# A change to a kernel

A Trainium2 kernel in Tile for eight cores. Each change is traced through the code before it is run; then its result is given, and at the end why.

## The inputs

From the reference program:

~~~python
kernel_name = 'mk_xattn_ffn_d1_seqx_r4_17b2b6'
~~~

The reference program's inputs, by name, type and shape, before any split over the cores:

~~~text
x: bfloat16 [1, 2048, 256]
ctx_1024: bfloat16 [1, 1601, 256]
L0_xattn_w1: bfloat16 [256, 1024]
L0_xattn_b1: bfloat16 [1024]
L0_xattn_w2: bfloat16 [1024, 256]
L0_xattn_b2: bfloat16 [256]
L0_xattn_g1: bfloat16 [256]
L0_xattn_beta1: bfloat16 [256]
L0_xattn_g2: bfloat16 [256]
L0_xattn_beta2: bfloat16 [256]
L0_xattn_g3: bfloat16 [256]
L0_xattn_beta3: bfloat16 [256]
L0_ffn_wg: bfloat16 [8, 256]
L0_ffn_w1: bfloat16 [8, 512, 256]
L0_ffn_w3: bfloat16 [8, 512, 256]
L0_ffn_w2: bfloat16 [8, 256, 512]
~~~

## The kernel

This version passes the check below.

~~~python
import numpy as np
import ml_dtypes
import concourse.bass as bass
import concourse.tile as tile
from concourse import mybir
BF = mybir.dt.bfloat16
F32 = mybir.dt.float32
ACTF = mybir.ActivationFunctionType
ALU = mybir.AluOpType
AX = mybir.AxisListType
EPS = 1e-5
NEG = -30000.0
def input_shard_spec():
    return {}
def kernel(tc: tile.TileContext, ins: dict, outs: list) -> None:
    nc = tc.nc
    out = outs[0]
    x = ins["x"][0, :, :]
    ctx = ins["ctx_1024"][0, :, :]
    P = 128
    D = 256
    NC = 13
    C = 64
    pq_ = np.arange(128)[:, None] - np.arange(128)[None, :]
    incl = np.where(pq_ <= 0, 0.0, NEG)
    excl = np.where(pq_ < 0, 0.0, NEG)
    mask_d = nc.inline_tensor(np.concatenate([incl] * 8 + [excl] * 7, axis=1).astype(ml_dtypes.bfloat16), name="causal")
    identf_d = nc.inline_tensor(np.eye(128).astype(np.float32), name="identity32")
    rank_d = nc.inline_tensor(np.concatenate([(pq_ <= 0) * 1.0, 128 * np.eye(128), np.tile(np.arange(129, 257), (128, 1))], axis=1).astype(ml_dtypes.bfloat16), name="ranks")
    ident_d = nc.inline_tensor(np.eye(128).astype(ml_dtypes.bfloat16), name="identity")
    pid_s = nc.sync.partition_id()
    from contextlib import ExitStack
    es = ExitStack()
    with es:
        const = es.enter_context(tc.tile_pool(name="const", bufs=1))
        work = es.enter_context(tc.tile_pool(name="work", bufs=3))
        small = es.enter_context(tc.tile_pool(name="small", bufs=6))
        psS = es.enter_context(tc.tile_pool(name="psS", bufs=6, space=bass.MemoryType.PSUM))
        psO = es.enter_context(tc.tile_pool(name="psO", bufs=1, space=bass.MemoryType.PSUM))
        nc.scalar.preload_act_table_set("natural_log_exp_and_others")
        es.enter_context(tc.manual_schedule(engines={mybir.EngineType.SP}))
        xq = const.tile([P, 2, D], BF, name="xq")
        nc.sync.dma_start(
            out=xq[:],
            in_=x.rearrange("(t p c) d -> p t c d", c=8, p=P)[:, :, bass.ds(pid_s, 1), :].rearrange("p t c d -> p t (c d)"),
        )
        ident = const.tile([P, P], BF, name="ident")
        nc.scalar.dma_start(out=ident[:], in_=ident_d[:, :])
        cv = const.tile([P, NC, D + 2], BF, name="cv")
        nc.sync.dma_start(out=cv[:, 0:4, 0:D], in_=ctx[0:512, :].rearrange("(j p) d -> p j d", p=P))
        nc.sync.dma_start(out=cv[:, 4:12, 0:D], in_=ctx[512:1536, :].rearrange("(j p) d -> p j d", p=P))
        nc.sync.dma_start(out=cv[0:65, 12, 0:D], in_=ctx[1536:1601, :])
        nc.sync.dma_start(out=cv[65:P, 12, 0:D], in_=ctx[0:63, :])
        mask = const.tile([P, 8 * P], BF, name="mask")
        nc.sync.dma_start(out=mask[:], in_=mask_d[:, bass.ds((7 - pid_s) * P, 8 * P)])
        vecs = const.tile([8, P], BF, name="vecs")
        for r, nme, n in ((0, "L0_xattn_g1", 2), (2, "L0_xattn_beta1", 2), (4, "L0_xattn_g2", 2), (6, "L0_xattn_beta2", 2)):
            nc.gpsimd.dma_start(out=vecs[r:r + n, :], in_=ins[nme][:].rearrange("(r p) -> r p", p=P))
        b1r = const.tile([8, P], BF, name="b1r")
        nc.gpsimd.dma_start(out=b1r[:], in_=ins["L0_xattn_b1"][:].rearrange("(r p) -> r p", p=P))
        wgn = const.tile([8, D], BF, name="wgn")
        nc.gpsimd.dma_start(out=wgn[:], in_=ins["L0_ffn_wg"][:, :])
        identf = const.tile([P, P], F32, name="identf")
        nc.gpsimd.dma_start(out=identf[:], in_=identf_d[:, :])
        rank = const.tile([P, 3 * P], BF, name="rank")
        nc.gpsimd.dma_start(out=rank[:], in_=rank_d[:, :])
        ones = const.tile([P, 512], BF, name="ones")
        nc.vector.memset(ones[:], 1.0)
        epst = const.tile([P, 1], F32, name="epst")
        nc.vector.memset(epst[:], EPS)
        mhalf = const.tile([P, 1], F32, name="mhalf")
        nc.vector.memset(mhalf[:], -0.5)
        warm = psO.tile([P, 512], F32, name="o0")
        for i in range(10):
            nc.tensor.matmul(warm[:], lhsT=ones[:, 0:P], rhs=ones[:], start=True, stop=True)
        msgv = const.tile([P, 2, D + 2], BF, name="msgv")
        nc.vector.memset(msgv[:, :, D:D + 2], 1.0)
        msgk = const.tile([P, 2, D], BF, name="msgk")
        yv = [const.tile([P, 8, D + 2], BF, name="yv%d" % t) for t in range(2)]
        yT = [const.tile([P, 8, D], BF, name="yT%d" % t) for t in range(2)]
        nc.vector.memset(cv[:, :, D:D + 1], 1.0)
        count = [0]
        class Unique:
            def tile(self, shape, dtype, name):
                count[0] += 1
                return const.tile(shape, dtype, name="%s_%d" % (name, count[0]))
        one = Unique()
        marks = []
        pows = []
        def after(inst):
            return tc.issue_after(inst.ins)
        def stats(src, n):
            mv = one.tile([P, n, 2], F32, name="mv%d" % n)
            for j in range(n):
                st = one.tile([P, 6], F32, name="bst")
                nc.vector.bn_stats(out=st[:], in_=src(j))
                aggr = nc.vector.bn_aggr(out=mv[:, j, :], in_=st[:])
                marks.append(aggr)
            rstd = one.tile([P, n, 1], F32, name="rstd%d" % n)
            nc.scalar.activation(rstd[:], mv[:, :, 1:2], ACTF.Ln, bias=epst[:])
            nc.scalar.activation(rstd[:], rstd[:], ACTF.Exp, scale=-0.5)
            return mv, rstd
        def normalize(dst, src, mv, rstd, j):
            return nc.vector.tensor_scalar(out=dst, in0=src, scalar1=mv[:, j, 0:1], scalar2=rstd[:, j, :], op0=ALU.subtract, op1=ALU.mult)
        yf = const.tile([P, 2, D], F32, name="yf")
        dl = const.tile([P, 2, D], BF, name="dl")
        sd = const.tile([P, 2, 1], F32, name="sd")
        junk = const.tile([P, D], BF, name="junk")
        def query(t):
            mv, rs = stats(lambda j: xq[:, t, :], 1)
            normalize(msgv[:, t, 0:D], xq[:, t, :], mv, rs, 0)
            pq = psO.tile([P, 2, P], BF, name="o%d" % t)
            for k in range(2):
                nc.tensor.transpose(pq[:, k, :], msgv[:, t, k * P:(k + 1) * P], ident[:])
            nc.vector.tensor_copy(msgk[:, t, :], pq[:].rearrange("p k q -> p (k q)"))
            return mv, rs
        def query_low(t, mv, rs):
            normalize(yf[:, t, :], xq[:, t, :], mv, rs, 0)
            nc.vector.tensor_sub(dl[:, t, :], yf[:, t, :], msgv[:, t, 0:D])
            nc.scalar.activation(junk[:], msgv[:, t, 0:D], ACTF.Square, scale=0.25, accum_out=sd[:, t, :])
        with tc.high_priority(5000):
            mv0, rs0 = query(0)
            with after(marks[-1]):
                mv1, rs1 = query(1)
        with tc.collective(replica_groups=[list(range(8))], shared_outs=[b[t][:] for b in (yT, yv) for t in range(2)], sems=4) as cc:
            moves = [(yT[0], msgk, 0), (yT[1], msgk, 1), (yv[0], msgv, 0), (yv[1], msgv, 1)]
            for sem, (dst, src, t) in zip(cc.sems, moves):
                cc.remote_dma_broadcast_einops(dst[:], src[:, t, :], remote_sem=sem, repeat="R p f -> S p R f")
            for sem, (dst, src, t) in zip(cc.sems, moves):
                cc.wait_inc(sem, 16, acquire=[dst[:]])
        query_low(0, mv0, rs0)
        query_low(1, mv1, rs1)
        w1t = const.tile([P, 8, 2, 512], BF, name="w1t")
        w3t = const.tile([P, 8, 2, 512], BF, name="w3t")
        w2t = const.tile([P, 8, 4, 256], BF, name="w2t")
        for e in range(8):
            if e == 1:
                rows = {}
                for nme in ("L0_xattn_g1", "L0_xattn_beta1", "L0_xattn_g2", "L0_xattn_beta2", "L0_xattn_b2", "L0_xattn_g3", "L0_xattn_beta3"):
                    tt = const.tile([P, D], BF, name="row_" + nme[9:])
                    nc.sync.dma_start(out=tt[:], in_=ins[nme][:][None, :].to_broadcast([P, D]))
                    rows[nme[9:]] = tt
                wf1 = const.tile([P, 2, 1024], BF, name="wf1")
                nc.sync.dma_start(out=wf1[:], in_=ins["L0_xattn_w1"][:, :].rearrange("(k p) f -> p k f", p=P))
                wf2 = const.tile([P, 8, D], BF, name="wf2")
                nc.sync.dma_start(out=wf2[:], in_=ins["L0_xattn_w2"][:, :].rearrange("(k p) d -> p k d", p=P))
            nc.sync.dma_start_transpose(out=w1t[:, e, :, :], in_=ins["L0_ffn_w1"][e, :, :])
            nc.sync.dma_start_transpose(out=w3t[:, e, :, :], in_=ins["L0_ffn_w3"][e, :, :])
            nc.sync.dma_start_transpose(out=w2t[:, e, :, :], in_=ins["L0_ffn_w2"][e, :, :])
        ct = const.tile([P, NC, 2, P], BF, name="ct")
        def ctx_keys():
            for b in range(0, NC, 3):
                n = min(3, NC - b)
                pc = psS.tile([P, 3, 2, P], BF, name="s")
                for j in range(n):
                    for k in range(2):
                        nc.tensor.transpose(pc[:, j, k, :], cv[:, b + j, k * P:(k + 1) * P], ident[:])
                nc.scalar.copy(ct[:, b:b + n, :, :], pc[:, 0:n, :, :])
        class Att:
            def __init__(self, t, qT, kT, vals, tiles, masked, own=None):
                self.t = t
                self.qT, self.kT, self.vals, self.tiles, self.masked, self.own = qT, kT, vals, tiles, masked, own
                first = len(tiles) - 4 * ((len(tiles) - 1) // 4) if len(tiles) % 4 == 0 else 4
                per = 4 if len(tiles) % 4 == 0 else 3
                self.banks = [tiles[:first]] + [tiles[i:i + per] for i in range(first, len(tiles), per)]
                self.S = []
                self.run = None
            def scores(self, which=None):
                for bk in self.banks if which is None else [self.banks[i] for i in which]:
                    s = psS.tile([P, 4, P], F32, name="s")
                    self.S.append(s)
                    first = True
                    jj0 = self.masked(bk[0][0])
                    if jj0 is not None:
                        nc.tensor.matmul(s[:].rearrange("p a b -> p (a b)"), lhsT=ident[:], rhs=mask[:, 128 * jj0:128 * jj0 + 512], start=True, stop=False)
                        first = False
                    for i, (j, w) in enumerate(bk):
                        for k in range(2):
                            nc.tensor.matmul(s[:, i, :], lhsT=self.kT(j, k), rhs=self.qT(k), start=first, stop=(i == len(bk) - 1 and k == 1))
                            first = False
                    n = len(bk)
                    if self.t == 1 and bk is self.banks[-1] and self.own is None:
                        self.fold()
                    elif self.t == 1:
                        cp = one.tile([P, 4, P], BF, name="cp")
                        nc.scalar.copy(cp[:, 0:n, :], s[:, 0:n, :])
                        if self.run is None:
                            self.run = cp
                        else:
                            nc.vector.tensor_max(self.run[:, 0:n, :], self.run[:, 0:n, :], cp[:, 0:n, :])
                        continue
                    mx = one.tile([P, P], BF, name="mx")
                    nc.vector.tensor_reduce(out=mx[:], in_=s[:, 0:n, :].rearrange("p k q -> p q k"), axis=AX.X, op=ALU.max)
                    if self.run is None:
                        self.run = mx
                    else:
                        r2 = one.tile([P, P], BF, name="run")
                        nc.vector.tensor_max(r2[:], self.run[:], mx[:])
                        self.run = r2
            def maxes(self):
                t = self.t
                if t == 1 and self.own is not None:
                    self.fold()
                self.top()
                return self.explode()
            def fold(self):
                h1 = one.tile([P, 2, P], BF, name="h1")
                nc.vector.tensor_max(h1[:], self.run[:, 0:2, :], self.run[:, 2:4, :])
                h2 = one.tile([P, P], BF, name="h2")
                nc.vector.tensor_max(h2[:], h1[:, 0, :], h1[:, 1, :])
                self.run = h2
            def top(self):
                t = self.t
                pm = psO.tile([P, P], BF, name="o%d" % t)
                self.pm_inst = nc.tensor.transpose(pm[:], self.run[:], ident[:])
                nm = one.tile([P, 1], F32, name="nm")
                nc.vector.tensor_reduce(out=nm[:], in_=pm[:], axis=AX.X, op=ALU.max, negate=True)
                dg = one.tile([P, P], BF, name="dg")
                self.dg_inst = nc.vector.tensor_scalar_mul(dg[:], ident[:], nm[:])
                self.nm, self.dg = nm, dg
            def explode(self):
                t, nm, dg = self.t, self.nm, self.dg
                if self.own is not None:
                    pd = one.tile([P, 1], F32, name="pd")
                    nb = one.tile([P, 1], F32, name="nmb")
                    nc.vector.tensor_scalar_mul(nb[:], nm[:], 1.0 / 16.0)
                    nc.scalar.activation(pd[:], self.own[0], ACTF.Exp, bias=nb[:])
                    dp = one.tile([P, P], BF, name="dp")
                    nc.vector.tensor_scalar_mul(dp[:], ident[:], pd[:])
                self.p = []
                for b, bk in enumerate(self.banks):
                    n = len(bk)
                    s = self.S[b]
                    nc.tensor.matmul(s[:, 0:n, :], lhsT=ones[:, 0:P], rhs=dg[:, None, :].to_broadcast([P, n, P]), start=False, stop=True, skip_group_check=True)
                    p = one.tile([P, 4, P], BF, name="p")
                    nc.scalar.activation(p[:, 0:n, :], s[:, 0:n, :], ACTF.Exp, scale=1.0 / 16.0)
                    self.p.append(p)
                O = psO.tile([P, 512], F32, name="o%d" % t)
                idx = 0
                last = len(self.tiles) - 1
                for b, bk in enumerate(self.banks):
                    for i, (j, w) in enumerate(bk):
                        nc.tensor.matmul(O[:, 0:D + 1], lhsT=self.p[b][0:w, i, :], rhs=self.vals(j)[0:w, 0:D + 1], start=(idx == 0), stop=(idx == last))
                        if idx == 0 and self.own is not None:
                            nc.tensor.matmul(O[:, 0:D], lhsT=dp[:], rhs=self.own[1], start=False, stop=False, skip_group_check=True)
                        idx += 1
                return O
        def keep_warm(t, n):
            w = psO.tile([P, 512], F32, name="o%d" % t)
            for i in range(n):
                nc.tensor.matmul(w[:, 0:D], lhsT=ident[:], rhs=ones[:, 0:D], start=True, stop=True)
        def residual(O, res):
            ri = one.tile([P, 1], F32, name="ri")
            nc.vector.reciprocal(ri[:], O[:, D:D + 1])
            r = one.tile([P, D], F32, name="r")
            nc.vector.scalar_tensor_tensor(out=r[:], in0=O[:, 0:D], scalar=ri[:], in1=res, op0=ALU.mult, op1=ALU.add)
            return r
        def moments(r):
            st = one.tile([P, 6], F32, name="bst")
            nc.vector.bn_stats(out=st[:], in_=r)
            mv = one.tile([P, 1, 2], F32, name="mvp")
            nc.vector.bn_aggr(out=mv[:, 0, :], in_=st[:])
            rs = one.tile([P, 1, 1], F32, name="rsp")
            ve = one.tile([P, 1], F32, name="ve")
            marks.append(nc.vector.tensor_scalar_add(ve[:], mv[:, 0, 1:2], EPS))
            pow_ = nc.gpsimd.tensor_tensor(out=rs[:, 0, :], in0=ve[:], in1=mhalf[:], op=ALU.pow)
            pows.append(pow_)
            return mv, rs
        def lnorm(r, name, pool=True, behind=None):
            mv, rs = moments(r[:]) if pool else stats(lambda j: r[:], 1)
            n = one.tile([P, D], F32, name=name)
            with after(behind) if behind else ExitStack():
                normalize(n[:], r[:], mv, rs, 0)
            return n
        def transposed(t, n, dst, scale, bias, dve=False):
            pt = psO.tile([P, 2, P], F32, name="o%d" % t)
            for k in range(2):
                transposed.last = nc.tensor.transpose(pt[:, k, :], n[:, k * P:(k + 1) * P], identf[:])
            for k in range(2):
                if scale is None:
                    nc.vector.tensor_copy(dst[:, k, :], pt[:, k, :])
                elif k == 0 or dve:
                    nc.vector.tensor_scalar(out=dst[:, k, :], in0=pt[:, k, :], scalar1=scale(k), scalar2=bias(k), op0=ALU.mult, op1=ALU.add)
                else:
                    nc.scalar.activation(dst[:, k, :], pt[:, k, :], ACTF.Identity, scale=scale(k), bias=bias(k))
        def self_att(t):
            tl = [(j, P) for j in range(8 * t + 8)]
            return Att(
                t, lambda k: msgk[:, t, k * P:(k + 1) * P],
                lambda j, k: yT[j // 8][:, j % 8, k * P:(k + 1) * P],
                lambda j: yv[j // 8][:, j % 8, :],
                tl, lambda j: j - 8 * t if j >= 8 * t else None, own=(sd[:, t, :], dl[:, t, :]))
        def ln1(t, O):
            r = residual(O, yf[:, t, :])
            if t == 0:
                keep_warm(t, 8)
            n1 = lnorm(r, "n1", t == 1)
            dst = one.tile([P, 2, P], BF, name="q2T")
            transposed(t, n1, dst, lambda k: cols[:, k:k + 1], lambda k: cols[:, 2 + k:3 + k], dve=(t == 1))
            y1 = one.tile([P, D], F32, name="y1")
            nc.gpsimd.tensor_mul(y1[:], n1[:], rows["g1"][:])
            nc.gpsimd.tensor_add(y1[:], y1[:], rows["beta1"][:])
            return dst, y1
        y2T = const.tile([P, 2, 2, P], BF, name="y2T")
        ctl = [(j, P) for j in range(12)] + [(12, 65)]
        def cross_att(t, q2T):
            return Att(
                t, lambda k: q2T[:, k, :],
                lambda j, k: ct[:, j, k, :],
                lambda j: cv[:, j, :], ctl, lambda j: None)
        def ln2(t, O, y1, then=None):
            r = residual(O, y1[:])
            n2 = lnorm(r, "n2", t == 1, then)
            transposed(t, n2, y2T[:, :, t, :], lambda k: cols[:, 4 + k:5 + k], lambda k: cols[:, 6 + k:7 + k], dve=True)
            y2 = one.tile([P, D], F32, name="y2")
            nc.gpsimd.tensor_mul(y2[:], n2[:], rows["g2"][:])
            nc.gpsimd.tensor_add(y2[:], y2[:], rows["beta2"][:])
            nc.gpsimd.tensor_add(y2[:], y2[:], rows["b2"][:])
            return y2
        every = [const.tile([P, 8, D], BF, name="every%d" % t) for t in range(2)]
        hT = const.tile([P, 2, 8, P], BF, name="hT")
        x1 = const.tile([P, 2, D], F32, name="x1")
        xb = const.tile([P, 2, D], F32, name="xb")
        xnTf = const.tile([P, 2, 2, P], F32, name="xnTf")
        xn = const.tile([P, 2, D], BF, name="xn")
        G = const.tile([P, 2, 8, C], BF, name="G")
        Gw = const.tile([P, 2, 8, C], BF, name="Gw")
        GwT = const.tile([P, 2, 4, P], BF, name="GwT")
        xeT = const.tile([P, 2, 2, 2, 4 * C], BF, name="xeT")
        we = const.tile([P, 2, 8], F32, name="we")
        def ffn(t):
            for h in range(2):
                if h == 0 and t == 0:
                    ph = psO.tile([P, 4, P], F32, name="o%d" % t)
                else:
                    ph = psS.tile([P, 4, P], F32, name="s")
                nc.tensor.matmul(ph[:].rearrange("p a b -> p (a b)"), lhsT=b1r[:], rhs=sel[:, 4 * h:4 * h + 4, :].rearrange("p a b -> p (a b)"), start=True, stop=False)
                for i in range(4):
                    f = 4 * h + i
                    for k in range(2):
                        nc.tensor.matmul(ph[:, i, :], lhsT=wf1[:, k, f * P:(f + 1) * P], rhs=y2T[:, k, t, :], start=False, stop=(i == 3 and k == 1))
                nc.scalar.activation(hT[:, t, 4 * h:4 * h + 4, :], ph[:], ACTF.Relu)
        def ffn_out(t, y2, behind=None):
            F = psO.tile([P, 512], F32, name="o%d" % t)
            for f in range(8):
                with after(behind) if behind and f else ExitStack():
                    nc.tensor.matmul(F[:, 0:D], lhsT=hT[:, t, f, :], rhs=wf2[:, f, :], start=(f == 0), stop=(f == 7))
            r = one.tile([P, D], F32, name="r")
            nc.vector.tensor_add(r[:], F[:, 0:D], y2[:])
            return r
        def ln34(t, r, behind=None):
            nc.gpsimd.tensor_add(xb[:, t, :], xq[:, t, :], rows["beta3"][:])
            mv, rs = moments(r[:])
            t3 = one.tile([P, D], F32, name="t3")
            nc.vector.scalar_tensor_tensor(out=t3[:], in0=r[:], scalar=mv[:, 0, 0:1], in1=rows["g3"][:], op0=ALU.subtract, op1=ALU.mult)
            with after(behind) if behind else ExitStack():
                nc.vector.scalar_tensor_tensor(out=x1[:, t, :], in0=t3[:], scalar=rs[:, 0, :], in1=xb[:, t, :], op0=ALU.mult, op1=ALU.add)
            return lnorm(x1[:, t, :], "n4", True)
        def turn(t, n4, behind=None):
            nc.scalar.copy(xn[:, t, :], n4[:])
            pt = psO.tile([P, 2, P], F32, name="o%d" % t)
            with after(behind) if behind else ExitStack():
                for k in range(2):
                    nc.tensor.transpose(pt[:, k, :], n4[:, k * P:(k + 1) * P], identf[:])
            return nc.vector.tensor_copy(xnTf[:, t, :, :], pt[:])
        mine = const.tile([P, 2, D], BF, name="mine")
        ov = out[0, :, :].rearrange("(t p c) d -> p t c d", c=8, p=P)
        codes = []
        load = const.tile([P, 2], BF, name="load")
        loads = const.tile([16, 8, 2], BF, name="loads")
        def router(t):
            pl = psO.tile([P, 8], F32, name="o%d" % t)
            for k in range(2):
                nc.tensor.matmul(pl[:], lhsT=xnTf[:, t, k, :], rhs=wgT[:, k, :], start=(k == 0), stop=(k == 1))
            mx8 = one.tile([P, 8], F32, name="mx8")
            nc.vector.max(mx8[:], pl[:])
            m = one.tile([P, 8], BF, name="m")
            nc.vector.tensor_scalar(out=m[:], in0=pl[:], scalar1=mx8[:, 1:2], scalar2=None, op0=ALU.is_ge)
            lg = one.tile([P, 8], F32, name="lg")
            nc.vector.tensor_copy(lg[:], pl[:])
            pc = psO.tile([P, 8], F32, name="o%d" % t)
            nc.tensor.matmul(pc[:], lhsT=rank[:, 0:P], rhs=m[:], start=True, stop=False)
            nc.tensor.matmul(pc[:], lhsT=rank[:, P:2 * P], rhs=m[:], start=False, stop=True)
            codes.append(pc)
            return t, lg, mx8, m
        def gates(t, lg, mx8, m):
            df = one.tile([P, 1], F32, name="df")
            with after(spread.last):
                nc.vector.tensor_sub(df[:], mx8[:, 0:1], mx8[:, 1:2])
            th = one.tile([P, 1], F32, name="th")
            nc.scalar.activation(th[:], df[:], ACTF.Tanh, scale=0.5)
            w2 = one.tile([P, 1], F32, name="w2")
            nc.vector.tensor_scalar(out=w2[:], in0=th[:], scalar1=-0.5, scalar2=0.5, op0=ALU.mult, op1=ALU.add)
            wa = one.tile([P, 8], F32, name="wa")
            nc.vector.tensor_scalar_mul(wa[:], m[:], w2[:])
            wb = one.tile([P, 8], F32, name="wb")
            nc.vector.tensor_scalar(out=wb[:], in0=lg[:], scalar1=mx8[:, 0:1], scalar2=th[:], op0=ALU.is_ge, op1=ALU.mult)
            nc.vector.tensor_add(we[:, t, :], wa[:], wb[:])
            pn = psO.tile([P, 8], F32, name="o%d" % t)
            nc.tensor.matmul(pn[:], lhsT=ones[:, 0:P], rhs=m[:], start=True, stop=True)
            nc.vector.tensor_reduce(out=load[:, t:t + 1], in_=pn[:], axis=AX.X, op=ALU.max)
        def spread(t, base, halves=(0, 1)):
            for h in halves:
                spread.last = nc.vector.tensor_tensor(
                    out=G[:, t, 4 * h:4 * h + 4, :], in0=rank[:, None, 2 * P + base:2 * P + base + C].to_broadcast([P, 4, C]),
                    in1=codes[t][:, 4 * h:4 * h + 4].unsqueeze(2).to_broadcast([P, 4, C]), op=ALU.is_equal)
                if base == 0 and h == 0:
                    kept = one.tile([P, 8], F32, name="code")
                    nc.vector.tensor_copy(kept[:], codes[t][:])
                    codes[t] = kept
                o = t == 1 and base == 0 and h == 0
                px = (psO if o else psS).tile([P, 2, 4 * C], F32, name="o1" if o else "s")
                for k in range(2):
                    nc.tensor.matmul(px[:, k, :], lhsT=xn[:, t, k * P:(k + 1) * P], rhs=G[:, t, 4 * h:4 * h + 4, :].rearrange("p e s -> p (e s)"), start=(k == 0), stop=(k == 1))
                for a in (0, 2 * C):
                    nc.scalar.copy(xeT[:, t, h, :, a:a + 2 * C], px[:, :, a:a + 2 * C])
        def weigh(t):
            for h in range(2):
                nc.gpsimd.tensor_mul(Gw[:, t, 4 * h:4 * h + 4, :], G[:, t, 4 * h:4 * h + 4, :], we[:, t, 4 * h:4 * h + 4].unsqueeze(2).to_broadcast([P, 4, C]))
        def combiner(t):
            pg = psS.tile([P, 4, P], BF, name="s")
            for j in range(4):
                nc.tensor.transpose(pg[:, j, :], Gw[:, t, 2 * j:2 * j + 2, :].rearrange("p e s -> p (e s)"), ident[:])
            nc.scalar.copy(GwT[:, t, :, :], pg[:])
        def last_downs(gTs, between):
            (e0, g0, x0, _), (e1, g1, x1_, _) = gTs
            py = psS.tile([P, 2, C], F32, name="s")
            for i in range(4):
                for dk in range(2):
                    nc.tensor.matmul(py[:, dk, :], lhsT=w2t[:, 6 + e0, i, dk * P:(dk + 1) * P], rhs=g0[:, i, x0, :], start=(i == 0 and dk == 0), stop=(i == 3 and dk == 1))
            yT_ = work.tile([P, 2, C], BF, name="ymL")
            nc.scalar.copy(yT_[:], py[:])
            between()
            rows = psS.tile([P, D], F32, name="s")
            for i in range(4):
                if i == 3:
                    pt = psS.tile([C, 2, P], BF, name="s")
                    for k in range(2):
                        nc.tensor.transpose(pt[:, k, :], yT_[:, k, :], ident[:])
                    y0 = work.tile([P, D], BF, name="ymk")
                    nc.vector.tensor_copy(y0[0:C, :], pt[:].rearrange("p k d -> p (k d)"))
                nc.tensor.matmul(rows[C:P, :], lhsT=g1[:, i, x1_, :], rhs=w2t[:, 6 + e1, i, :], start=(i == 0), stop=(i == 3))
            return y0, rows[C:P, :]
        def last_combine(y0, rows, acc):
            for a in (0, P):
                (nc.scalar.copy if a else nc.vector.tensor_copy)(y0[C:P, a:a + P], rows[:, a:a + P])
                nc.tensor.matmul(acc[:, a:a + P], lhsT=GwT[:, 1, 3, :], rhs=y0[:, a:a + P], start=False, stop=(a > 0))
            nc.vector.tensor_add(mine[:, 1, :], acc[:, 0:D], x1[:, 1, :])
        def up(t, j):
            split = (t, j) == (1, 3)
            out = []
            for es_ in ((0,), (1,)) if split else ((0, 1),):
                n = len(es_)
                p1 = psS.tile([P, 4, n, C], F32, name="s")
                p3 = psS.tile([P, 4, n, C], F32, name="s")
                for pp_, wt in ((p1, w1t), (p3, w3t)):
                    for x_, e in enumerate(es_):
                        a = (2 * j + e) % 4 * C
                        for i in range(4):
                            for k in range(2):
                                mm = nc.tensor.matmul(pp_[:, i, x_, :], lhsT=wt[:, 2 * j + e, k, i * P:(i + 1) * P], rhs=xeT[:, t, j // 2, k, a:a + C], start=(x_ == 0 and i == 0 and k == 0), stop=(x_ == n - 1 and i == 3 and k == 1))
                up.last = mm
                gT = work.tile([P, 4, n, C], BF, name="gTs" if split else "gT")
                s1 = work.tile([P, 4, n, C], BF, name="s1s" if split else "s1")
                nc.scalar.activation(s1[:], p1[:], ACTF.Silu)
                for a, b in ((0, 2), (2, 4)) if t == 0 else ((0, 4),):
                    with after(up.behind) if up.behind else ExitStack():
                        mul = nc.vector.tensor_mul(gT[:, a:b, :, :], p3[:, a:b, :, :], s1[:, a:b, :, :])
                out += [(e, gT, x_, mul) for x_, e in enumerate(es_)]
            return out
        def down(t, j, gTs):
            py = psS.tile([P, 2, 2, C], F32, name="s")
            todo = [(e, gT, x_, i, dk) for e, gT, x_, _ in gTs for i in range(4) for dk in range(2)]
            if gTs[0][1] is gTs[1][1]:
                todo.sort(key=lambda v: v[3])
            for n, (e, gT, x_, i, dk) in enumerate(todo):
                down.last = nc.tensor.matmul(py[:, dk, e, :], lhsT=w2t[:, 2 * j + e, i, dk * P:(dk + 1) * P], rhs=gT[:, i, x_, :], start=(n == 0), stop=(n == len(todo) - 1))
            yT_ = work.tile([P, 2, P], BF, name="ymT")
            nc.scalar.copy(yT_[:], py[:].rearrange("p k e s -> p k (e s)"))
            return yT_
        def turn_back(t, j, yT_):
            pt = psS.tile([P, 2, P], BF, name="s")
            for k in range(2):
                nc.tensor.transpose(pt[:, k, :], yT_[:, k, :], ident[:])
            yk = work.tile([P, D], BF, name="ymk")
            nc.vector.tensor_copy(yk[:], pt[:].rearrange("p k d -> p (k d)"))
            return yk
        def combine(t, j, yk, acc, start=True):
            nc.tensor.matmul(acc[:, 0:D], lhsT=GwT[:, t, j, :], rhs=yk[:], start=(start and j == 0), stop=(j == 3), skip_group_check=not start)
            if j == 3 and start:
                nc.vector.tensor_add(mine[:, t, :], acc[:, 0:D], x1[:, t, :])
        def send(t, dst=None, src=None):
            dst = dst or every[t]
            src = src or mine
            parts = [(0, P)] if t == 0 else [(0, 64), (64, P)]
            with tc.collective(replica_groups=[list(range(8))], shared_outs=[dst[:]], sems=len(parts)) as cc:
                for sem, (a, b) in zip(cc.sems, parts):
                    cc.remote_dma_broadcast_einops(dst[a:b, :, :], src[a:b, t, :], remote_sem=sem, repeat="R p f -> S p R f")
                for sem, (a, b) in zip(cc.sems, parts):
                    cc.wait_inc(sem, 16, acquire=[dst[a:b, :, :]])
            for i, (a, b) in enumerate(parts):
                (nc.scalar if i else nc.sync).dma_start(out=ov[a:b, t, :, :], in_=dst[a:b, :, :])
        def share_loads():
            nc.gpsimd.tensor_copy(loads[:, 0, 0:1], load[0:16, 1:2])
            with tc.collective(replica_groups=[list(range(8))], shared_outs=[loads[:]], sems=1) as cc:
                cc.remote_dma_broadcast_einops(loads[:], load[0:16, :], remote_sem=cc.sems[0], repeat="R p f -> S p R f")
                cc.wait_inc(cc.sems[0], 16, acquire=[loads[:]])
            top = const.tile([16, 1], mybir.dt.int32, name="top")
            nc.vector.tensor_reduce(out=top[:], in_=loads[:].rearrange("p r t -> p (r t)"), axis=AX.X, op=ALU.max)
            return top
        def overflow(top):
            busiest = nc.values_load(top[0:1, 0:1], min_val=0, max_val=P)
            mine2 = const.tile([P, 2, D], BF, name="mine2")
            every2 = [const.tile([P, 8, D], BF, name="every2%d" % t) for t in range(2)]
            with tc.If(busiest > C):
                for t in range(2):
                    spread(t, C)
                    weigh(t)
                    combiner(t)
                    for j in range(4):
                        combine(t, j, turn_back(t, j, down(t, j, up(t, j))), acc[t], start=False)
                    nc.vector.tensor_add(mine2[:, t, :], acc[t][:, 0:D], x1[:, t, :])
                    send(t, every2[t], mine2)
        def first():
            return tc.high_priority(5000)
        pv = psO.tile([P, 8], BF, name="o1")
        nc.tensor.transpose(pv[:], vecs[:], ident[0:8, 0:8])
        cols = const.tile([P, 8], F32, name="cols")
        nc.vector.tensor_copy(cols[:], pv[:])
        sel = const.tile([8, 8, P], BF, name="sel")
        nc.gpsimd.tensor_copy(sel[:], ident[0:8, 0:8].unsqueeze(2).to_broadcast([8, 8, P]))
        wgT = const.tile([P, 2, 8], F32, name="wgT")
        pw = psO.tile([P, 2, 8], BF, name="o1")
        for k in range(2):
            nc.tensor.transpose(pw[:, k, :], wgn[:, k * P:(k + 1) * P], ident[0:8, 0:8])
        nc.vector.tensor_copy(wgT[:], pw[:])
        ctx_keys()
        with first():
            a0 = self_att(0)
            a0.scores()
            O0 = a0.maxes()
        a1 = self_att(1)
        with after(a0.dg_inst):
            a1.scores()
        with first():
            q20, y10 = ln1(0, O0)
        O1 = a1.maxes()
        with first():
            c0 = cross_att(0, q20)
            c0.scores()
            O0 = c0.maxes()
        with after(c0.dg_inst):
            q21, y11 = ln1(1, O1)
        with first():
            y20 = ln2(0, O0, y10)
        c1 = cross_att(1, q21)
        with after(marks[-1]):
            c1.scores()
        with first():
            ffn(0)
        with tc.high_priority(9000):
            c1.top()
        with first():
            r0 = ffn_out(0, y20, c1.pm_inst)
        O1 = c1.explode()
        sil = one.tile([P, 1], F32, name="sil")
        nc.scalar.activation(sil[:], c1.p[-1][:, 0, 0:1], ACTF.Silu)
        with first():
            turned = turn(0, ln34(0, r0))
        fill = psS.tile([P, 512], F32, name="s")
        for i in range(13):
            nc.tensor.matmul(fill[:, 0:D], lhsT=c1.p[-1][:, 0, :], rhs=ones[:, 0:D], start=True, stop=True)
        for i in range(4):
            nc.tensor.matmul(fill[:, 0:D], lhsT=xn[:, 0, 0:P], rhs=ones[:, 0:D], start=True, stop=True)
        with first():
            y21 = ln2(1, O1, y11, turned)
        with after(transposed.last):
            for i in range(4):
                nc.tensor.matmul(fill[:, 0:D], lhsT=xn[:, 0, 0:P], rhs=ones[:, 0:D], start=True, stop=True)
        with first():
            front = router(0)
            ffn(1)
            spread(0, 0, (0,))
            r1 = ffn_out(1, y21)
            gates(*front)
            spread(0, 0, (1,))
            weigh(0)
        acc, g, ys = {}, {}, {}
        up.behind = None
        def moe_up(t, j):
            g[t, j] = up(t, j)
        def moe_down(t, j):
            ys[t, j] = down(t, j, g[t, j])
            if j == 0:
                combiner(t)
                acc[t] = psO.tile([P, 512], F32, name="o%d" % t)
        def moe_back(t, j):
            ys[t, j] = turn_back(t, j, ys[t, j])
        def moe_combine(t, j):
            combine(t, j, ys[t, j], acc[t])
        moe_up(0, 0)
        with first():
            n4 = ln34(1, r1, g[0, 0][0][3])
        up.behind = marks[-1]
        moe_up(0, 1)
        up.behind = None
        moe_down(0, 0)
        moe_up(0, 2)
        with first():
            turned = turn(1, n4, up.last)
        moe_back(0, 0)
        moe_down(0, 1)
        up.behind = turned
        moe_up(0, 3)
        up.behind = None
        with first():
            front = router(1)
            spread(1, 0, (0,))
            gates(*front)
        top = share_loads()
        nc.gpsimd.tensor_copy(every[0][:, 0, 0:1], g[0, 3][0][1][:, 0, 0, 0:1])
        moe_down(0, 2)
        moe_back(0, 1)
        moe_combine(0, 0)
        moe_up(1, 0)
        moe_down(0, 3)
        moe_back(0, 2)
        moe_combine(0, 1)
        spread(1, 0, (1,))
        weigh(1)
        moe_up(1, 1)
        moe_back(0, 3)
        moe_combine(0, 2)
        moe_combine(0, 3)
        send(0)
        moe_down(1, 0)
        moe_up(1, 2)
        moe_down(1, 1)
        moe_back(1, 0)
        moe_up(1, 3)
        moe_combine(1, 0)
        moe_down(1, 2)
        moe_back(1, 1)
        ends = last_downs(g[1, 3], lambda: moe_back(1, 2))
        moe_combine(1, 1)
        moe_combine(1, 2)
        last_combine(*ends, acc[1])
        send(1)
        overflow(top)
~~~

## The check

Each version is built for the chip and then run in the instruction-level simulator with its race detector on. The run must end, and the outputs must be finite and agree with the reference within bounds. A version can fail by a data race, a semaphore race, a deadlock, NaN or inf, wrong values, a read of memory that it has not written, or a refusal by the build. The simulator fills memory that was never written with NaN and refuses most reads of bytes that still belong to an earlier tile. Tile gives a tile its slot at its first write; tiles of one tag take their slots in the order in which the code first writes them, while other ready work may be reordered; a deadlock over slots is found when the kernel is built. The race detector takes semaphore waits and drains, with what follows from them, as order. Queue order serves between TensorE's matmuls and transposes, except in the row-tile case below; on another engine it does not order a compute instruction's write after an earlier compute instruction's read, whatever the distance. It also counts as data races, when nothing orders them, two engines on one PSUM bank and 32-partition quadrant, reads included; two matmuls from different row tiles of one tiling mode into one bank and quadrant; and two Pool instructions in which different Q7 cores both read or both write the same 16 partitions, the cores being counted from each operand's start partition. A wait on an engine's compute instruction covers its earlier compute instructions. Most reads of SBUF or PSUM bytes last written under another tensor's name are refused, padding included.

## Change 1, to the kernel above

~~~diff
--- before.py
+++ after.py
@@ -437,14 +437,16 @@
                     pt = psS.tile([C, 2, P], BF, name="s")
                     for k in range(2):
                         nc.tensor.transpose(pt[:, k, :], yT_[:, k, :], ident[:])
-                    y0 = work.tile([P, D], BF, name="ymk")
-                    nc.vector.tensor_copy(y0[0:C, :], pt[:].rearrange("p k d -> p (k d)"))
+                    y0 = work.tile([C, D], BF, name="yl0")
+                    nc.scalar.copy(y0[:], pt[:].rearrange("p k d -> p (k d)"))
                 nc.tensor.matmul(rows[C:P, :], lhsT=g1[:, i, x1_, :], rhs=w2t[:, 6 + e1, i, :], start=(i == 0), stop=(i == 3))
             return y0, rows[C:P, :]
         def last_combine(y0, rows, acc):
-            for a in (0, P):
-                (nc.scalar.copy if a else nc.vector.tensor_copy)(y0[C:P, a:a + P], rows[:, a:a + P])
-                nc.tensor.matmul(acc[:, a:a + P], lhsT=GwT[:, 1, 3, :], rhs=y0[:, a:a + P], start=False, stop=(a > 0))
+            nc.tensor.matmul(acc[:, 0:D], lhsT=GwT[0:C, 1, 3, :], rhs=y0[:], start=False, stop=False)
+            for a, copy in ((0, nc.vector.tensor_copy), (P, nc.scalar.copy)):
+                y1 = work.tile([P, P], BF, name="yl1%d" % a)
+                copy(y1[C:P, :], rows[:, a:a + P])
+                nc.tensor.matmul(acc[:, a:a + P], lhsT=GwT[C:P, 1, 3, :], rhs=y1[C:P, :], start=False, stop=(a > 0))
             nc.vector.tensor_add(mine[:, 1, :], acc[:, 0:D], x1[:, 1, :])
         def up(t, j):
             split = (t, j) == (1, 3)
~~~

### Trace

1. Hunk 1, in `last_downs`: `y0` becomes a `[C, D]` tile of new tag `yl0` instead of `[P, D]` of `ymk`, and its copy moves from DVE to ACT. Hunk 2, in `last_combine`: the two K=128 matmuls become one K=64 matmul over `GwT[0:C]` and `y0` into `acc[:, 0:D]`, then two K=64 matmuls over `GwT[C:P]` and new tiles `yl10` and `yl1128`. The bank of `acc[1]`, the bank of `rows` and three work tags of 3 slots are touched.

2. Space: 3 × (512 + 256 + 256) = 3072 bytes per partition are new. Named const tiles sum to about 146,432, with `w1t`, `w3t`, `w2t` at 16,384 each. Tiles from `one` add about 49,248: 14 `p` and 7 `cp` of 1024 bytes, 20 fp32 rows of 1024 (`r`, `n*`, `y*`, `t3`), and 8,768 in smaller ones, less some padding doubt. Correction: 14,336 + 7,168 + 18,432 (18 such rows: 6 `r`, 6 `n`, 4 `y`, 2 `t3`) + 9,312 = 49,248. Old work tags take 13,056. The total goes from 208,736 to 211,808 against about 212,800 (about 208 KiB). It fits by about 1,000 bytes, unless something unseen is reserved.

3. Operands and first writes. `y0[0:64, 0:256]` is written whole by ACT from `pt` `[64, 2, 128]`, then read whole. `y1` is `[128, 128]`, but only partitions 64–127 are written and only `y1[C:P, :]` is read. `GwT[0:C]` pairs with a moving operand at partition 0, and `GwT[C:P]` with one at 64, so the row starts agree. `combiner(1)` wrote all of `GwT[:, 1]`. No unwritten read arises.

4. Arithmetic. Slots 0–63 of pair 3 belong to expert 6 (`y0`), slots 64–127 to expert 7 (`rows[C:P]`). Contracting them separately and adding into `acc` gives the former sum. All three matmuls have `start=False`, so the bits set by `moe_combine(1, 0)` stay set. If the writes land in turn, the values are right.

5. `rows` is read by DVE for a=0 and by ACT for a=128, in one bank. Tile serializes two engines on one bank of a tensor, so the pair does not collide. The removed `ymk` allocation takes no semaphore of its own away.

6. Row tiles in `acc`. The first new matmul has K=64 at SBUF partition 0: row tile 0 of the 64-row mode. The next has K=64 at partition 64: row tile 64 of that mode. Each has M=128, so both write all four quadrants of the bank of `acc[1]`, and for a=0 columns 0–127 are identical. The Trainium skill's PSUM page says different row tiles may not access one bank at the same time and that software must synchronize them. Does anything here order them?

7. The second matmul waits for the DVE copy of `rows[:, 0:128]`. That copy waits for the last `rows` matmul, i=3. Where does i=3 stand? It needs only `g1` and `w2t`, both already used by i=0..2, and precedes `last_combine` in the code. The first new matmul waits for the ACT copy of `y0`, and behind `moe_combine(1, 1)` and `(1, 2)` on `acc`. So i=3 lies before it on TensorE, and a wait on i=3 says nothing about the new matmul.

8. Does the third matmul fare better? It waits for the ACT copy of `rows[:, 128:256]`, which follows `y0`'s ACT copy and perhaps the DVE copy. Neither waits on the first new matmul. Its columns 128–255 also overlap the first one's. The two later matmuls share row tile 64, so queue order serves between them alone.

9. Could Tile's write-after-write dependency on `acc` supply the wait? Both are TensorE instructions, for which it relies on queue order; that order does not hold across row tiles. The earlier `moe_combine` matmuls are K=128, hence another mode. The later `tensor_add` reading `acc` waits after the last matmul and cannot separate the first from the second. In the former code each combine had K=128, so the pair never existed.

10. Weighing: the unordered pair `GwT[0:C, 1, 3, :]` and `GwT[C:P, 1, 3, :]` into `acc[1]` follows from the code on the expected schedule. Only an odd order, with i=3 issued after the first new matmul, would close it for both. The thin space margin is the second candidate, then wrong sums from the same pair. The forecast is a data race in PSUM between two row tiles.

Verdict before the run: it fails with a data race (chance of passing: 7 in 100).

### Result

The version failed with a data race.

~~~text
concourse.bass_interp.WorkerRaceCondition: Worker process crashed during simulation: 1 (exit code 1), 2 (exit code 1), 3 (exit code 1), 4 (exit code 1), 5 (exit code 1), 6 (exit code 1), 7 (exit code 1), 8 (exit code 1)
Worker 1 raised bass_rust.PsumBankConflict: PSUM bank conflict (core 0): PE WRITE(o1_1325) and the earlier PE WRITE(o1_1325) both use PSUM bank 7, partitions 0-31, and nothing orders them: the earlier instruction is PE instruction #1464 and engine PE is only synchronized with PE instructions through #1458. PSUM collision: two Tensor Engine matmuls from different row tiles (stationary operands at SBUF partitions 0 and 64, tiling mode 64x128) write the same PSUM bank quadrant (partitions 0-127 and 0-127) without ordering. The PE array runs different row tiles of one tiling mode concurrently; on  [cut]
Prior Instruction I-1485 :  PE Matmult wait:S[Activation_88]>=76 out=[dt.float32@o1_1325_set:[[512, 128], [1, 256]]] in=[dt.bfloat16@yl0_1480_set:[[256, 64], [1, 256]], dt.bfloat16@GwT_264_set+896:[[1024, 64], [1, 128]]] start_tensor_calc=False stop_tensor_calc=False tile_size=(64, 128) tile_position=(0, 0) ldweights=False  update:S[PE_88]++1 layer=timed_kernel
Current Instruction I-1488 :  PE Matmult wait:S[DVE_88]>=150 out=[dt.float32@o1_1325_set:[[512, 128], [1, 128]]] in=[dt.bfloat16@yl10_1486_set+8192:[[128, 64], [1, 128]], dt.bfloat16@GwT_264_set+66432:[[1024, 64], [1, 128]]] start_tensor_calc=False stop_tensor_calc=False tile_size=(64, 128) tile_position=(64, 0) ldweights=False  update:S[PE_88]++1 layer=timed_kernel
Prior Instruction Traceback:
File "kernel.py", line 649, in kernel
last_combine(*ends, acc[1])
File "kernel.py", line 445, in last_combine
nc.tensor.matmul(acc[:, 0:D], lhsT=GwT[0:C, 1, 3, :], rhs=y0[:], start=False, stop=False)
~~~

## Trying a fix

Steps 6, 7 and 9 found this fault: I-1485 (`yl0`, position (0, 0)) and I-1488 (`yl10`, position (64, 0)), both 64x128, write `o1_1325` in bank 7 unordered. A K=128 first matmul with zeroed lower rows removes the tile pair and keeps `y0` separate.

~~~diff
--- before.py
+++ after.py
@@ -438,10 +438,11 @@
                     for k in range(2):
                         nc.tensor.transpose(pt[:, k, :], yT_[:, k, :], ident[:])
-                    y0 = work.tile([C, D], BF, name="yl0")
-                    nc.scalar.copy(y0[:], pt[:].rearrange("p k d -> p (k d)"))
+                    y0 = work.tile([P, D], BF, name="yl0")
+                    nc.vector.memset(y0[C:P, :], 0.0)
+                    nc.scalar.copy(y0[0:C, :], pt[:].rearrange("p k d -> p (k d)"))
                 nc.tensor.matmul(rows[C:P, :], lhsT=g1[:, i, x1_, :], rhs=w2t[:, 6 + e1, i, :], start=(i == 0), stop=(i == 3))
             return y0, rows[C:P, :]
         def last_combine(y0, rows, acc):
-            nc.tensor.matmul(acc[:, 0:D], lhsT=GwT[0:C, 1, 3, :], rhs=y0[:], start=False, stop=False)
+            nc.tensor.matmul(acc[:, 0:D], lhsT=GwT[:, 1, 3, :], rhs=y0[:], start=False, stop=False)
             for a, copy in ((0, nc.vector.tensor_copy), (P, nc.scalar.copy)):
                 y1 = work.tile([P, P], BF, name="yl1%d" % a)
~~~

The first matmul now spans all 128 rows, so the only 64-row matmuls into `acc` share position (64, 0), where queue order serves. `GwT` is finite and the padding zero, so expert 7 enters once, through `y1`. Space is unchanged, since `yl0` keeps 512 bytes per slot. The new DVE memset and the ACT copy write disjoint partitions. The remaining risk is the detector's treatment of a 128-row matmul beside a 64-row one, though I-1485 passed behind such matmuls. Chance of passing: 86 in 100.

The patched version passed the check.

The run confirms that this pair of row tiles no longer stops the check; the patched version was not run on a chip. By the stated rule the patch cures the fault without added order: the 64-row matmuls left all sit at partition 64. It gives up the half-height first contraction and adds a memset. Zero-filling `y1[0:C, :]` as well, with 128-row matmuls, would also remove the mixed modes in one bank.

## Why change 1 failed

The deciding rule, from the message and the PSUM page of the Trainium skill, is that queue order does not serve between row tiles of one tiling mode in one bank and quadrant. The first kernel was protected by K=128 operands in every matmul into `acc`.

A chip would be harmed if the two overlap in time: the PSUM page measured error 1004 at four or more fp32 columns per matmul, and these write 256 and 128.

The trace in hindsight. The forecast was right, and by the real cause. Steps 6, 7 and 9 decided it, and they hold.

Step 2 is false where it says "20 fp32 rows" and "8,768 in smaller ones": there are 18 rows (6 `r`, 6 `n`, 4 `y`, 2 `t3`) and the smaller tiles make 9,312 bytes. The step corrects both itself. Its total holds: 146,432 + 49,248 + 13,056 = 208,736, and 3,072 more gives 211,808.

The simulation started, so the space doubt is settled. Step 8's pair, the third matmul against the first, was not reached in the failing run. The patched version has neither pair, since its first matmul is no longer a 64-row one.

To carry over. When two matmuls from different row tiles of one tiling mode write one PSUM bank and quadrant, check that something beyond TensorE queue order, such as a wait covering the first, separates them. Splitting a full-height contraction into operands starting at partitions 0 and 64 makes such a pair.
